# A change to a kernel

A Trainium2 kernel in Tile for eight cores. Each change is traced through the code before it is run; then its result is given, and at the end why.

## The inputs

From the reference program:

~~~python
kernel_name = 'mk_xattn_ffn_d1_seqx_r4_90013c'
~~~

The reference program's inputs, by name, type and shape, before any split over the cores:

~~~text
x: bfloat16 [4, 512, 512]
fside_BxS2xS2_0: bfloat16 [4, 512, 512]
ctx_1024: bfloat16 [4, 512, 256]
L0_ffn_gate_w: bfloat16 [8, 512]
L0_ffn_w1: bfloat16 [8, 512, 2048]
L0_ffn_b1: bfloat16 [8, 2048]
L0_ffn_w2: bfloat16 [8, 2048, 512]
L0_ffn_b2: bfloat16 [8, 512]
~~~

## The kernel

This version passes the check below.

~~~python
import concourse.bass as bass
import concourse.tile as tile
from concourse import mybir
from concourse.libnrt import CoreAddress, get_dma_mask_from_physical
from concourse.libnrt_rust import logical_to_physical_core_id
BF = mybir.dt.bfloat16
F16 = mybir.dt.float16
F32 = mybir.dt.float32
U32 = mybir.dt.uint32
U16 = mybir.dt.uint16
ALU = mybir.AluOpType
ACTF = mybir.ActivationFunctionType
AX = mybir.AxisListType
RND = 1536.0
EPS = 1e-6
LN_EPS = 1e-5
QMAX = 127.0
GROUPS = [list(range(8))]
PRE = 768
def input_shard_spec():
    return {
        "x": (("core_a", "core_b"), "hbm", None),
        "fside_BxS2xS2_0": (("core_a", "core_b"), None, None),
        "ctx_1024": (("core_a", "core_b"), None, None),
    }
def kernel(tc, ins, outs):
    nc = tc.nc
    x, guw, dw_in = ins["x"], ins["fside_BxS2xS2_0"], ins["ctx_1024"]
    gate_w, w1, b1, w2, b2 = (ins["L0_ffn_" + n] for n in ("gate_w", "w1", "b1", "w2", "b2"))
    out = outs[0]
    out_rows = out[:, :, :].rearrange("b s d -> (b s) d")
    V, S, G, PE = nc.vector, nc.scalar, nc.gpsimd, nc.tensor
    with tc.sbuf_pool(name="sb", bufs=1) as sb, tc.psum_pool(name="ps", bufs=7) as pp, \
            tc.psum_pool(name="pq", bufs=1) as pq:
        def T(shape, dt, name):
            return sb.tile(shape, dt, name=name)
        def P(shape, dt, name):
            return pp.tile(shape, dt, name=name, tag="ps")
        ident = T([128, 128], BF, "ident")
        identh = T([128, 128], F16, "identh")
        ones = T([128, 128], BF, "ones")
        xt = T([128, 2, 512], BF, "xt")
        w2s = [T([128, 16, 512], BF, f"w2s{k}") for k in range(2)]
        w = w2s[1][:, 0:4, :]
        wab = w2s[1][:, 4:8, :]
        wT = w2s[1][:, 8:12, :]
        dw = T([128, 4, 256], BF, "dw")
        gw = T([8, 512], BF, "gw")
        b1r = T([128, 128], BF, "b1r")
        w1p = T([128, 8, 4, PRE], BF, "w1p")
        gat = [T([128, 8, 512], BF, f"gat{t}") for t in range(2)]
        axp = T([128, 4], F32, "axp")
        amp = T([128, 2], F32, "amp")
        lgall = T([1, 8, 8], F32, "lgall")
        epsb = T([128, 1], F32, "epsb")
        dum = T([128, 1], F32, "dum")
        wrm = T([128, 512], BF, "wrm")
        wps = [pq.tile([128, 512], F32, name="wps", tag="pq")]
        def warm(n, cols=256):
            for _ in range(n):
                PE.matmul(wps[0][:, 0:cols], ones[:], wrm[:, 0:cols], start=True, stop=True)
        def dummy(func):
            S.activation(dum[:], epsb[:], func)
        with tc.manual_schedule():
            xr = x[0].rearrange("(t p) d -> p t d", p=128)
            wr = guw[0].rearrange("(k p j) d -> k p j d", k=2, p=128)
            nc.sync.dma_start(out=xt[:, 0, :], in_=xr[:, 0, :])
            nc.sync.dma_start(out=xt[:, 1, :], in_=xr[:, 1, :])
            for k in range(2):
                nc.sync.dma_start(out=w[:, 2 * k:2 * k + 2, :], in_=wr[k])
            nc.sync.dma_start(out=dw[:], in_=dw_in[0].rearrange("(t p) d -> p t d", p=128))
            nc.sync.dma_start(out=gw[:], in_=gate_w[:, :])
            nc.sync.dma_start(out=b1r[:], in_=b1[:, :].rearrange("e (t p) -> (e t) p", p=128))
            G.memset(ident[:], 0.0)
            G.affine_select(out=ident[:], in_=ident[:], compare_op=ALU.not_equal, fill=1.0, base=0,
                            pattern=[[-1, 128]], channel_multiplier=1)
            V.memset(epsb[:], LN_EPS)
            V.memset(ones[:], 1.0)
            V.memset(wrm[:], 1.0)
            dummy(ACTF.Sqrt)
        with tc.collective(replica_groups=GROUPS, sems=7,
                           shared_outs=[axp[:], amp[:], lgall[:], gat[0][:], gat[1][:]]) as cc, tc.manual_schedule():
            G.memset(gat[0][:], 0.0)
            G.memset(gat[1][:, 0:4, :], 0.0)
            V.tensor_copy(identh[:], ident[:])
            xn = T([128, 2, 512], BF, "xn")
            st = T([128, 2, 6], F32, "st")
            mv = T([128, 2, 2], F32, "mv")
            sd = T([128, 2], F32, "sd")
            rs = T([128, 2], F32, "rs")
            xnT = T([128, 2, 4, 128], BF, "xnT")
            amx = T([128, 2, 4], BF, "amx")
            axo = T([128, 4], F32, "axo")
            ptx = []
            def xtrans(t):
                ps = P([128, 4, 128], BF, f"ptx{t}")
                for c in range(4):
                    PE.transpose(ps[:, c, :], xn[:, t, c * 128:(c + 1) * 128], ident[:])
                ptx.append(ps)
            ptw = {}
            def wtrans(c):
                ps = P([128, 4, 128], BF, f"wt{c}")
                for t in range(4):
                    PE.transpose(ps[:, t, :], w[:, t, c * 128:(c + 1) * 128], ident[:])
                ptw[c] = ps
            def norm(dst, src, mvt, rst, t):
                V.tensor_scalar(dst[:, t, :], src[:, t, :], mvt[:, t, 0:1], rst[:, t:t + 1], ALU.subtract, ALU.mult)
            V.bn_stats(st[:, 0, :], xt[:, 0, :])
            V.bn_aggr(mv[:, 0, :], st[:, 0, :])
            S.activation(sd[:, 0:1], mv[:, 0, 1:2], ACTF.Sqrt, bias=epsb[:])
            V.bn_stats(st[:, 1, :], xt[:, 1, :])
            V.reciprocal(rs[:, 0:1], sd[:, 0:1])
            V.bn_aggr(mv[:, 1, :], st[:, 1, :])
            S.activation(wab[:, 0, :], w[:, 0, :], ACTF.Abs)
            S.activation(sd[:, 1:2], mv[:, 1, 1:2], ACTF.Sqrt, bias=epsb[:])
            norm(xn, xt, mv, rs, 0)
            V.reciprocal(rs[:, 1:2], sd[:, 1:2])
            norm(xn, xt, mv, rs, 1)
            aw = T([128, 4], F32, "aw")
            adw = T([128, 2], F32, "adw")
            adh = T([128, 2, 2], F32, "adh")
            dwT = T([128, 2, 512], BF, "dwT")
            ptd = []
            def dtr(c):
                if c == 0:
                    ps = P([128, 4, 128], BF, "dwt0")
                else:
                    ps = pq.tile([128, 4, 128], BF, name="dwt1", tag="pq")
                for t in range(4):
                    PE.transpose(ps[:, t, :], dw[:, t, :].rearrange("p (i j) -> p j i", j=2)[:, c, :], ident[:])
                ptd.append(ps)
            def xcopy(t):
                S.copy(xnT[:, t, :, :], ptx[t][:])
            def wcopy(c):
                S.copy(wT[:, c, :], ptw[c][:].rearrange("p t o -> p (t o)"))
            def maxrow(dst, src):
                V.tensor_reduce(dst, src, AX.X, ALU.max, apply_absolute_value=True)
            def absT(src, n, name):
                ps = P([128, n, 128], BF, name)
                for c in range(n):
                    PE.transpose(ps[:, c, :], src(c), ident[:])
                return ps
            for t in range(1, 4):
                S.activation(wab[:, t, :], w[:, t, :], ACTF.Abs)
            def swap(mine, theirs, sem):
                incs = set()
                for arm in tc.SwitchCoreId([mybir.EngineType.Pool], n=128):
                    r = arm.logical % 8
                    p = logical_to_physical_core_id(arm.logical - r + (r ^ 1), arm.node_id_4)
                    dst = CoreAddress.from_physical(p)
                    mask = get_dma_mask_from_physical(arm.pa.phys, p)
                    incs.add(mask.bit_count())
                    incs.add(get_dma_mask_from_physical(p, arm.pa.phys).bit_count())
                    cc.remote_dma(theirs[:], mine[:], remote_sem=sem, pid=dst.pnc, routing_id=dst.rid, dma_engine_mask=mask)
                assert len(incs) == 1
                return incs.pop()
            warm(8, 512)
            xtrans(0)
            wtrans(0)
            xtrans(1)
            wtrans(1)
            dtr(0)
            wcopy(0)
            for t in range(2):
                maxrow(amx[:, t, :], ptx[t][:])
            V.tensor_tensor(wab[:, 0:2, :], wab[:, 0:2, :], wab[:, 2:4, :], ALU.max)
            axr = T([128, 4], F32, "axr")
            V.scalar_tensor_tensor(axo[:], amx[:, 0, :], EPS, amx[:, 1, :], ALU.max, ALU.max)
            V.tensor_tensor(wab[:, 0, :], wab[:, 0, :], wab[:, 1, :], ALU.max)
            V.reciprocal(axr[:], axo[:])
            incx = swap(axr, axp, cc.sems[6])
            def preload(lo, hi, e0, e1):
                V.memset(w1p[:, e0:e1, 0, lo:lo + 1], 0.0)
                for e in range(e0, e1):
                    nc.sync.dma_start(out=w1p[:, e, :, lo:hi], in_=w1[e, :, lo:hi].rearrange("(c p) f -> p c f", p=128))
            preload(0, 256, 0, 8)
            preload(256, PRE, 0, 3)
            xcopy(0)
            wcopy(1)
            xcopy(1)
            S.copy(dwT[:, 0, :], ptd[0][:].rearrange("p t o -> p (t o)"))
            pwa = absT(lambda c: wab[:, 0, c * 128:(c + 1) * 128], 4, "pwa")
            for c in range(2, 4):
                wtrans(c)
            wcopy(2)
            V.tensor_reduce(aw[:], pwa[:], AX.X, ALU.max)
            def diag_s(dst, sc_, c):
                V.tensor_scalar(dst[:, c, :], ident[:], sc_[:, c:c + 1], None, ALU.mult)
            def diag_si(dst, sc_, c):
                V.tensor_scalar(dst[:, c, :], ident[:], sc_[:, c:c + 1], 1.0 / EPS, ALU.mult, ALU.min)
            q1 = T([128, 4], F32, "q1")
            r1 = T([128, 4], F32, "r1")
            s1 = T([128, 4], F32, "s1")
            s1i = T([128, 4], F32, "s1i")
            ds1 = T([128, 4, 128], BF, "ds1")
            ds1i = T([128, 4, 128], BF, "ds1i")
            cc.wait_inc(cc.sems[6], incx, acquire=[axp[:]])
            V.tensor_tensor(q1[:], axp[:], axr[:], ALU.min)
            V.scalar_tensor_tensor(r1[:], aw[:], EPS, q1[:], ALU.max, ALU.mult)
            S.activation(s1i[:], r1[:], ACTF.Sqrt)
            wcopy(3)
            dummy(ACTF.Silu)
            maxrow(adh[:, 0, 0:1], dwT[:, 0, 0:256])
            V.reciprocal(s1[:], s1i[:])
            for c in range(4):
                diag_si(ds1i, s1i, c)
            V.tensor_scalar(s1[:], s1[:], EPS, None, ALU.max)
            G.tensor_scalar(ds1[:, 3, :], ident[:], s1[:, 3:4], None, ALU.mult)
            for c in range(3):
                diag_s(ds1, s1, c)
            warm(4)
            wxn = {}
            def scaled(name, lhs, dsx, nch):
                ps = P([128, nch * 128], F32, name)
                for c in range(nch):
                    PE.matmul(ps[:, c * 128:(c + 1) * 128], lhs(c), dsx[:, c, :], start=True, stop=True)
                wxn[name] = ps
            rm = T([128, 6], F32, "rm")
            sc = T([128, 6], BF, "sc")
            scf = T([128, 6], F32, "scf")
            mm = T([128, 6], F32, "mm")
            qn = T([128, 6, 512], F16, "qn")
            xq = T([128, 4, 256], BF, "xq")
            wq = T([128, 4, 512], BF, "wq")
            order = [("x", 0, 0), ("x", 1, 1), ("w", 0, 2), ("w", 2, 3), ("w", 1, 4), ("w", 3, 5)]
            def lhs_of(kind, t):
                if kind == "x":
                    return lambda c: xnT[:, t, c, :]
                return lambda c: wT[:, c, t * 128:(t + 1) * 128]
            for kind, t, i in order:
                scaled(f"ws{i}", lhs_of(kind, t), ds1 if kind == "w" else ds1i, 4)
            def red(i):
                V.tensor_reduce(rm[:, i:i + 1], wxn[f"ws{i}"][:], AX.X, ALU.max, apply_absolute_value=True)
            def mkscale(i, n=2):
                V.tensor_scalar(sc[:, i:i + n], rm[:, i:i + n], EPS, 1.0 / QMAX, ALU.max, ALU.mult)
            def mkm(i, n=2):
                V.reciprocal(mm[:, i:i + n], sc[:, i:i + n])
                G.tensor_copy(scf[:, i:i + n], sc[:, i:i + n])
            def quant(i):
                S.activation(qn[:, i, :], wxn[f"ws{i}"][:], ACTF.Copy, bias=RND, scale=mm[:, i:i + 1])
            tp = {}
            def qtrans(i):
                ps = P([128, 4, 128], F16, f"qt{i}")
                for c in range(4):
                    PE.transpose(ps[:, c, :], qn[:, i, c * 128:(c + 1) * 128], identh[:])
                tp[i] = ps
            def qevac(i, dst, t):
                V.tensor_scalar(dst[:, :, t * 128:(t + 1) * 128], tp[i][:], RND, None, ALU.subtract)
            xd = T([128, 2, 512], BF, "xd")
            tx = {}
            def xdeq(t):
                V.tensor_scalar(xd[:, t, :], qn[:, t, :], RND, scf[:, t:t + 1], ALU.subtract, ALU.mult)
            def xqtrans(t):
                ps = P([128, 4, 128], BF, f"xqt{t}")
                for c in range(4):
                    PE.transpose(ps[:, c, :], xd[:, t, c * 128:(c + 1) * 128], ident[:])
                tx[t] = ps
            def xevac(t):
                V.tensor_copy(xq[:, :, t * 128:(t + 1) * 128], tx[t][:])
            junk = T([128, 2, 512], BF, "junk")
            wsa = T([128, 3, 512], BF, "wsa")
            def abs_(i):
                S.activation(wsa[:, i - 2, :], wxn[f"ws{i}"][:], ACTF.Abs)
            def max_(i):
                V.tensor_scalar(junk[:, i % 2, :], wsa[:, i - 2, :], 0.0, None, ALU.max, ALU.max, accum_out=rm[:, i:i + 1])
            for i in range(2, 5):
                abs_(i)
            red(0); red(1); mkscale(0)
            max_(2)
            mkm(0)
            quant(0); quant(1)
            warm(14)
            max_(3)
            mkscale(2)
            max_(4)
            mkm(2)
            quant(2); quant(3)
            mkscale(4, 1)
            xdeq(0)
            xqtrans(0)
            mkm(4, 1)
            quant(4)
            red(5)
            xdeq(1)
            qtrans(2)
            xqtrans(1)
            mkscale(5, 1)
            xevac(0)
            mkm(5, 1)
            quant(5)
            G.memset(gat[1][:, 4:8, :], 0.0)
            qevac(2, wq, 0)
            xevac(1)
            qtrans(3)
            qevac(3, wq, 2)
            hps = {}
            def half(j, k):
                hp = P([128, 256], F32, f"hp{j}{k}")
                o = j + 2 * k
                hps[j, k] = hp
                for t in range(2 if o == 0 else 1):
                    ts = slice(t * 128, (t + 1) * 128) if o == 0 else slice(0, 256)
                    for c in range(4):
                        PE.matmul(hp[:, ts], wq[:, c, o * 128:(o + 1) * 128], xq[:, c, ts], start=(c == 0), stop=(c == 3))
                    if o == 0 and t == 0:
                        qtrans(4)
            dtr(1)
            S.activation(wsa[:, 0, :], ptd[1][:].rearrange("p t o -> p (t o)"), ACTF.Abs)
            half(0, 0)
            qtrans(5)
            half(0, 1)
            adwe = T([128, 2], F32, "adwe")
            radw = T([128, 2], F32, "radw")
            qevac(4, wq, 1)
            maxrow(adh[:, 1, 0:1], dwT[:, 0, 256:512])
            qevac(5, wq, 3)
            half(1, 0)
            half(1, 1)
            aT = T([128, 2, 256], BF, "aT")
            sil = T([128, 2, 256], BF, "sil")
            amo = T([128, 2], F32, "amo")
            amoe = T([128, 2], F32, "amoe")
            for j in range(2):
                S.activation(sil[:, j, :], hps[j, 0][:], ACTF.Silu, scale=scf[:, 2 + 2 * j:3 + 2 * j])
                if j == 0:
                    S.copy(dwT[:, 1, :], ptd[1][:].rearrange("p t o -> p (t o)"))
                V.scalar_tensor_tensor(aT[:, j, :], hps[j, 1][:], scf[:, 3 + 2 * j:4 + 2 * j], sil[:, j, :],
                                       ALU.mult, ALU.mult)
                if j == 0:
                    V.scalar_tensor_tensor(adwe[:, 0:1], adh[:, 0, 0:1], EPS, adh[:, 1, 0:1], ALU.max, ALU.max)
                maxrow(amo[:, j:j + 1], aT[:, j, :])
                if j == 0:
                    V.tensor_scalar(junk[:, 0, :], wsa[:, 0, :], EPS, None, ALU.max, ALU.max, accum_out=adwe[:, 1:2])
            wps[0] = pq.tile([128, 512], F32, name="wps2", tag="pq")
            warm(7)
            dummy(ACTF.Sqrt)
            inc = swap(amo, amp, cc.sems[0])
            gp = P([128, 4, 8], BF, "gp")
            for c in range(4):
                PE.transpose(gp[:, c, :], gw[:, c * 128:(c + 1) * 128], ident[0:8, 0:8])
            gT = T([128, 4, 8], BF, "gT")
            gTf = T([128, 4, 8], F32, "gTf")
            b1p = P([128, 128], BF, "b1p")
            PE.transpose(b1p[:], b1r[:], ident[:])
            b1T = T([128, 8, 16], F32, "b1T")
            warm(4)
            V.reciprocal(radw[:], adwe[:])
            V.tensor_scalar(adwe[:], adwe[:], EPS * EPS, EPS, ALU.mult, ALU.max)
            V.tensor_tensor(amoe[:], adwe[:], amo[:], ALU.max)
            cc.wait_inc(cc.sems[0], inc, acquire=[amp[:]])
            q2 = T([128, 2], F32, "q2")
            s2 = T([128, 2], F32, "s2")
            s2i = T([128, 2], F32, "s2i")
            ds2 = T([128, 2, 128], BF, "ds2")
            ds2i = T([128, 2, 128], BF, "ds2i")
            for c in range(2):
                V.scalar_tensor_tensor(q2[:, c:c + 1], amp[:, c:c + 1], amoe[:, c:c + 1], radw[:, c:c + 1], ALU.max, ALU.mult)
            S.activation(s2[:], q2[:], ACTF.Sqrt)
            preload(256, PRE, 3, 8)
            S.activation(ds2[:, 1, :], ident[:], ACTF.Copy, scale=s2[:, 1:2])
            diag_s(ds2, s2, 0)
            V.reciprocal(s2i[:], s2[:])
            for c in range(2):
                diag_s(ds2i, s2i, c)
            S.copy(dum[0:1, :], gat[0][0:1, 0, 0:1])
            S.copy(dum[0:1, :], gat[1][0:1, 0, 0:1])
            S.copy(gT[:], gp[:])
            S.copy(gTf[:], gp[:])
            S.copy(b1T[:].rearrange("p e t -> p (e t)"), b1p[:])
            warm(3)
            rm2 = T([128, 6], F32, "rm2")
            sc2 = T([128, 6], BF, "sc2")
            scf2 = T([128, 6], F32, "scf2")
            mm2 = T([128, 6], F32, "mm2")
            qn2 = qn[:, :, 0:256]
            aq = T([128, 2, 256], BF, "aq")
            dq = T([128, 2, 512], BF, "dq")
            p2 = {}
            def scaled2(i0, lhs, dsx):
                ps = P([128, 2, 256], F32, f"w2s_{i0}")
                for k in range(2):
                    for c in range(2):
                        PE.matmul(ps[:, k, c * 128:(c + 1) * 128], lhs(k, c), dsx[:, c, :], start=True, stop=True)
                p2[i0] = ps
            def red2(i0):
                V.tensor_reduce(rm2[:, i0:i0 + 2], p2[i0][:], AX.X, ALU.max, apply_absolute_value=True)
            def mkscale2(i0, n):
                V.tensor_scalar(sc2[:, i0:i0 + n], rm2[:, i0:i0 + n], EPS, 1.0 / QMAX, ALU.max, ALU.mult)
            def mkm2(i0, n):
                V.reciprocal(mm2[:, i0:i0 + n], sc2[:, i0:i0 + n])
                G.tensor_copy(scf2[:, i0:i0 + n], sc2[:, i0:i0 + n])
            def quant2(i0):
                for k in range(2):
                    S.activation(qn2[:, i0 + k, :], p2[i0][:, k, :], ACTF.Copy, bias=RND, scale=mm2[:, i0 + k:i0 + k + 1])
            adqn = T([128, 2, 256], BF, "adqn")
            def adeq(k):
                V.tensor_scalar(adqn[:, k, :], qn2[:, k, :], RND, scf2[:, k:k + 1], ALU.subtract, ALU.mult)
            def atrans(k):
                ps = P([128, 2, 128], BF, f"a2t_{k}")
                for c in range(2):
                    PE.transpose(ps[:, c, :], adqn[:, k, c * 128:(c + 1) * 128], ident[:])
                V.tensor_copy(aq[:, :, k * 128:(k + 1) * 128], ps[:])
            scaled2(2, lambda k, c: dwT[:, c, k * 128:(k + 1) * 128], ds2)
            scaled2(4, lambda k, c: dwT[:, c, (k + 2) * 128:(k + 3) * 128], ds2)
            scaled2(0, lambda k, c: aT[:, c, k * 128:(k + 1) * 128], ds2i)
            yp0 = P([128, 512], F32, "yp0")
            yp1 = [P([128, 256], F32, f"yp1{h}") for h in range(2)]
            PE.matmul(yp0[:], ident[:], xt[:, 0, :], start=True, stop=False)
            for h in range(2):
                PE.matmul(yp1[h][:], ident[:], xt[:, 1, h * 256:(h + 1) * 256], start=True, stop=False)
            dqn = T([128, 4, 256], BF, "dqn")
            def ddeq(k):
                V.tensor_scalar(dqn[:, k, :], qn2[:, 2 + k, :], RND, scf2[:, 2 + k:3 + k], ALU.subtract, ALU.mult)
            def dtrans(k0):
                ps = P([128, 2, 2, 128], BF, f"dqt_{k0}")
                for k in range(2):
                    for c in range(2):
                        PE.transpose(ps[:, c, k, :], dqn[:, k0 + k, c * 128:(c + 1) * 128], ident[:])
                dtp[k0] = ps
            dtp = {}
            def devac(eng, k0):
                op = eng.copy if eng is S else eng.tensor_copy
                op(dq[:, :, k0 * 128:k0 * 128 + 256], dtp[k0][:].rearrange("p c k o -> p c (k o)"))
            ws2a = wsa
            def abs2(i0, b):
                S.activation(ws2a[:, b, :], p2[i0][:].rearrange("p k n -> p (k n)"), ACTF.Abs)
            def max2(i0, b, k):
                V.tensor_scalar(junk[:, k, 0:256], ws2a[:, b, k * 256:k * 256 + 256], 0.0, None, ALU.max, ALU.max,
                                accum_out=rm2[:, i0 + k:i0 + k + 1])
            red2(2)
            abs2(4, 0)
            abs2(0, 1)
            mkscale2(2, 2)
            mkm2(2, 2)
            quant2(2)
            max2(4, 0, 0)
            max2(4, 0, 1)
            mkscale2(4, 2)
            max2(0, 1, 0)
            mkm2(4, 2)
            quant2(4)
            max2(0, 1, 1)
            ddeq(0)
            mkscale2(0, 2)
            ddeq(1)
            mkm2(0, 2)
            quant2(0)
            ddeq(2)
            ddeq(3)
            warm(14)
            dtrans(0)
            dtrans(2)
            adeq(0)
            devac(V, 0)
            devac(S, 2)
            adeq(1)
            atrans(0)
            atrans(1)
            x1 = T([128, 2, 512], F32, "x1")
            st2 = T([128, 3, 6], F32, "st2")
            mv2 = T([128, 2, 2], F32, "mv2")
            sd2 = T([128, 2], F32, "sd2")
            rs2 = T([128, 2], F32, "rs2")
            xn2 = T([128, 2, 512], BF, "xn2")
            for j in range(2):
                PE.matmul(yp0[:], aq[:, j, 0:128], dq[:, j, :], start=False, stop=(j == 1))
            for h in range(2):
                for j in range(2):
                    PE.matmul(yp1[h][:], aq[:, j, 128:256], dq[:, j, h * 256:(h + 1) * 256], start=False, stop=(j == 1))
            x1b = T([128, 512], BF, "x1b")
            wrm2 = T([128, 8], BF, "wrm2")
            nmb = T([128, 1], BF, "nmb")
            rsb = T([128, 1], BF, "rsb")
            V.bn_stats(st2[:, 0, :], yp0[:])
            for h in range(2):
                S.copy(x1[:, 1, h * 256:(h + 1) * 256], yp1[h][:])
            S.copy(x1[:, 0, :], yp0[:])
            V.bn_stats(st2[:, 1, :], x1[:, 1, 0:256])
            G.tensor_copy(x1b[:], x1[:, 1, :])
            V.bn_aggr(mv2[:, 0, :], st2[:, 0, :])
            S.activation(sd2[:, 0:1], mv2[:, 0, 1:2], ACTF.Sqrt, bias=epsb[:])
            V.bn_stats(st2[:, 2, :], x1[:, 1, 256:512])
            V.bn_aggr(mv2[:, 1, :], st2[:, 1:3, :])
            V.reciprocal(rs2[:, 0:1], sd2[:, 0:1])
            V.memset(wrm2[:], 1.0)
            S.activation(sd2[:, 1:2], mv2[:, 1, 1:2], ACTF.Sqrt, bias=epsb[:])
            G.tensor_scalar(nmb[:], mv2[:, 1, 0:1], -1.0, None, ALU.mult)
            def norm2(t):
                norm(xn2, x1, mv2, rs2, t)
            norm2(0)
            with nc.allow_low_precision(reason="column sums for the router, rounded like xn2"):
                V.reciprocal(rsb[:], sd2[:, 1:2])
            V.reciprocal(rs2[:, 1:2], sd2[:, 1:2])
            dummy(ACTF.Gelu_apprx_tanh)
            PE.matmul(wps[0][:, 0:8], ones[:], wrm2[:], start=True, stop=True)
            warm(2)
            warm(1, 128)
            xsp = P([128, 4], F32, "xsp")
            for c in range(4):
                cs = slice(c * 128, (c + 1) * 128)
                PE.matmul(xsp[:, c:c + 1], xn2[:, 0, cs], ones[:, 0:1], start=True, stop=False)
                PE.matmul(xsp[:, c:c + 1], nmb[:].to_broadcast([128, 128]), rsb[:], start=False, stop=False)
                PE.matmul(xsp[:, c:c + 1], x1b[:, cs], rsb[:], start=False, stop=True)
            xs = T([128, 4], F32, "xs")
            V.tensor_copy(xs[:], xsp[:])
            norm2(1)
            xn2T = T([128, 4, 256], BF, "xn2T")
            x2t = [P([128, 2, 256], BF, f"x2t{i}") for i in range(2)]
            def x2trans(t, c):
                PE.transpose(x2t[c // 2][:, c % 2, t * 128:(t + 1) * 128], xn2[:, t, c * 128:(c + 1) * 128], ident[:])
            for c in range(3):
                x2trans(0, c)
            lp = P([1, 8], F32, "lp")
            for c in range(4):
                PE.matmul(lp[:], xs[:, c:c + 1], gTf[:, c, :], start=(c == 0), stop=(c == 3))
            lr = T([1, 8], F32, "lr")
            V.tensor_copy(lr[:], lp[:])
            inc = cc.remote_dma_broadcast_einops(lgall[:], lr[:], remote_sem=cc.sems[1], repeat="R p f -> S p R f")
            def touch(lo, cols):
                for e in range(8):
                    PE.matmul(wps[0][:, 0:cols], w1p[:, e, 0, lo:lo + 128], wrm[:, 0:cols], start=True, stop=True)
            x2trans(0, 3)
            warm(1, 192)
            x2trans(1, 0)
            x2trans(1, 1)
            V.tensor_copy(xn2T[:, 0:2, :], x2t[0][:])
            x2trans(1, 2)
            x2trans(1, 3)
            S.copy(xn2T[:, 2:4, :], x2t[1][:])
            touch(0, 128)
            touch(256, 64)
            Lp = P([128, 2, 8], F32, "Lp")
            for t in range(2):
                for c in range(4):
                    PE.matmul(Lp[:, t, :], xn2T[:, c, t * 128:(t + 1) * 128], gT[:, c, :], start=(c == 0), stop=(c == 3))
            cc.wait_inc(cc.sems[1], inc, acquire=[lgall[:]])
            lsum = T([1, 8], F32, "lsum")
            V.tensor_reduce(lsum[:], lgall[:].rearrange("p r e -> p e r"), AX.X, ALU.add)
            top = T([1, 8], F32, "top")
            V.max(top[:], lsum[:])
            idx = T([1, 8], U32, "idx")
            V.max_index(idx[:], top[:], lsum[:])
            first = [PRE, 0]
            w1s = [T([128, 4, 2048 - first[k]], BF, f"w1s{k}") for k in range(2)]
            b2s = T([128, 2, 512], BF, "b2s")
            b1s = T([128, 2, 16], F32, "b1s")
            ls = T([128, 2, 2], F32, "ls")
            es = []
            ep = []
            ev = []
            def load(eng, k):
                return eng.value_load(idx[0:1, k:k + 1], min_val=0, max_val=7)
            for k in range(2):
                es.append(load(nc.sync, k))
                src = w1[bass.ds(es[k], 1), :, :].rearrange("e (c p) f -> p (e c) f", p=128)
                cuts = [PRE, 1024, 1280, 1664, 2048] if k == 0 else [0, 512, 1024, 1536, 2048]
                for lo, hi in zip(cuts, cuts[1:]):
                    nc.sync.dma_start(out=w1s[k][:, :, lo - first[k]:hi - first[k]], in_=src[:, :, lo:hi])
                ev.append(load(nc.vector, k))
                V.tensor_copy(b1s[:, k, :], b1T[:, bass.ds(ev[k], 1), :].rearrange("p e t -> p (e t)"))
            for k in range(2):
                nc.sync.dma_start(out=b2s[:, k, :], in_=b2[bass.ds(es[k], 1), :].to_broadcast([128, 512]))
                src = w2[bass.ds(es[k], 1), :, :].rearrange("e (t p) d -> p (e t) d", p=128)
                for q in range(4):
                    nc.sync.dma_start(out=w2s[k][:, q * 4:(q + 1) * 4, :], in_=src[:, q * 4:(q + 1) * 4, :])
            hT = [T([128, 16, 256], BF, f"hT{k}") for k in range(2)]
            def hid(k, f):
                ps = P([128, 256], F32, f"fh{k}_{f}")
                for c in range(4):
                    if f * 128 < first[k]:
                        lhs = w1p[:, bass.ds(ep[k], 1), c, f * 128:(f + 1) * 128].rearrange("p e f -> p (e f)")
                    else:
                        lhs = w1s[k][:, c, f * 128 - first[k]:f * 128 - first[k] + 128]
                    PE.matmul(ps[:], lhs, xn2T[:, c, :], start=(c == 0), stop=(c == 3))
                S.activation(hT[k][:, f, :], ps[:], ACTF.Gelu_apprx_tanh, bias=b1s[:, k, f:f + 1])
            ep.append(load(nc.tensor, 0))
            for f in range(7):
                hid(0, f)
            L = T([128, 2, 8], F32, "L")
            V.tensor_copy(L[:], Lp[:])
            for k in range(2):
                V.tensor_copy(ls[:, :, k:k + 1], L[:, :, bass.ds(ev[k], 1)])
            for f in range(7, 16):
                hid(0, f)
            for f in range(16):
                hid(1, f)
            mx = T([128, 2], F32, "mx")
            V.tensor_tensor(mx[:], ls[:, :, 0], ls[:, :, 1], ALU.max)
            df = T([128, 2, 2], F32, "df")
            for k in range(2):
                V.tensor_tensor(df[:, :, k], ls[:, :, k], mx[:], ALU.subtract)
            ex = T([128, 2, 2], F32, "ex")
            S.activation(ex[:], df[:], ACTF.Exp)
            sm = T([128, 2], F32, "sm")
            V.tensor_tensor(sm[:], ex[:, :, 0], ex[:, :, 1], ALU.add)
            V.reciprocal(sm[:], sm[:])
            rw = T([128, 2, 2], F32, "rw")
            for k in range(2):
                V.tensor_tensor(rw[:, :, k], ex[:, :, k], sm[:], ALU.mult)
            for t in range(2):
                for k in range(2):
                    V.scalar_tensor_tensor(x1[:, t, :], b2s[:, k, :], rw[:, t, k:k + 1], x1[:, t, :], ALU.mult, ALU.add)
            fin = [T([128, 512], BF, f"fin{t}") for t in range(2)]
            acc = [T([128, 512], F32, f"acc{t}") for t in range(2)]
            ov = out_rows.rearrange("(r t p) d -> t p r d", t=2, p=128)
            def store(t, lo, hi):
                nc.sync.dma_start(out=ov[t][:, 0:1, lo:hi], in_=fin[t][:, lo:hi].rearrange("p (o d) -> p o d", o=1))
                nc.sync.dma_start(out=ov[t][:, 1:8, lo:hi], in_=gat[t][:, 1:8, lo:hi])
            def send(i, t, lo, hi, stored):
                for arm in tc.SwitchCoreId([mybir.EngineType.Pool, mybir.EngineType.SP], n=128):
                    r = arm.logical % 8
                    base = arm.logical - r
                    p0 = logical_to_physical_core_id(base, arm.node_id_4)
                    if r == 0:
                        total = 0
                        for q in range(1, 8):
                            pq_ = logical_to_physical_core_id(base + q, arm.node_id_4)
                            total += get_dma_mask_from_physical(pq_, p0).bit_count()
                        cc.wait_inc(cc.sems[2 + i], total, acquire=[gat[t][:, :, lo:hi]])
                        if stored:
                            store(t, *stored)
                    else:
                        dst = CoreAddress.from_physical(p0)
                        cc.remote_dma(gat[t][:, r, lo:hi], fin[t][:, lo:hi], remote_sem=cc.sems[2 + i], pid=dst.pnc,
                                      routing_id=dst.rid, dma_engine_mask=get_dma_mask_from_physical(arm.pa.phys, p0))
            def down(k, t, lo, hi):
                ps = P([128, hi - lo], F32, f"fy{k}{t}{lo}")
                for f in range(16):
                    PE.matmul(ps[:], hT[k][:, f, t * 128:(t + 1) * 128], w2s[k][:, f, lo:hi], start=(f == 0), stop=(f == 15))
                base, dst = (x1[:, t, lo:hi], acc[t]) if k == 0 else (acc[t][:, lo:hi], fin[t])
                V.scalar_tensor_tensor(dst[:, lo:hi], ps[:], rw[:, t, k:k + 1], base, ALU.mult, ALU.add)
            down(0, 0, 0, 512)
            down(0, 1, 0, 256)
            down(1, 0, 0, 512)
            send(0, 0, 0, 512, (0, 512))
            down(1, 1, 0, 256)
            send(1, 1, 0, 256, (0, 256))
            down(0, 1, 256, 384)
            down(1, 1, 256, 384)
            send(2, 1, 256, 384, None)
            down(0, 1, 384, 512)
            down(1, 1, 384, 512)
            send(3, 1, 384, 512, (256, 512))
~~~

## The check

Each version is built for the chip and then run in the instruction-level simulator with its race detector on. The run must end, and the outputs must be finite and agree with the reference within bounds. A version can fail by a data race, a semaphore race, a deadlock, NaN or inf, wrong values, a read of memory that it has not written, or a refusal by the build. The simulator fills memory that was never written with NaN and refuses most reads of bytes that still belong to an earlier tile. Tile gives a tile its slot at its first write; tiles of one tag take their slots in the order in which the code first writes them, while other ready work may be reordered; a deadlock over slots is found when the kernel is built.

## Change 1, to the kernel above

~~~diff
--- before.py
+++ after.py
@@ -44,12 +44,14 @@
         w = w2s[1][:, 0:4, :]
         wab = w2s[1][:, 4:8, :]
         wT = w2s[1][:, 8:12, :]
-        dw = T([128, 4, 256], BF, "dw")
+        dw = T([128, 2, 4, 128], BF, "dw")
         gw = T([8, 512], BF, "gw")
         b1r = T([128, 128], BF, "b1r")
         w1p = T([128, 8, 4, PRE], BF, "w1p")
         gat = [T([128, 8, 512], BF, f"gat{t}") for t in range(2)]
-        axp = T([128, 4], F32, "axp")
+        axp = T([128, 8], F32, "axp")
+        wm = [T([128, 514], BF, f"wm{k}") for k in range(2)]
+        wv = [T([128, 514], BF, f"wv{k}") for k in range(2)]
         amp = T([128, 2], F32, "amp")
         lgall = T([1, 8, 8], F32, "lgall")
         epsb = T([128, 1], F32, "epsb")
@@ -63,12 +65,14 @@
             S.activation(dum[:], epsb[:], func)
         with tc.manual_schedule():
             xr = x[0].rearrange("(t p) d -> p t d", p=128)
-            wr = guw[0].rearrange("(k p j) d -> k p j d", k=2, p=128)
             nc.sync.dma_start(out=xt[:, 0, :], in_=xr[:, 0, :])
             nc.sync.dma_start(out=xt[:, 1, :], in_=xr[:, 1, :])
-            for k in range(2):
-                nc.sync.dma_start(out=w[:, 2 * k:2 * k + 2, :], in_=wr[k])
-            nc.sync.dma_start(out=dw[:], in_=dw_in[0].rearrange("(t p) d -> p t d", p=128))
+            h = nc.sync.partition_id() % 2
+            wr = guw[0].rearrange("(k h p) d -> h p k d", k=2, h=2)
+            nc.sync.dma_start(out=w[:, 0:2, :], in_=wr[bass.ds(h, 1)].rearrange("h p k d -> p (h k) d"))
+            dr = dw_in[0].rearrange("(t p) (h i) -> h p t i", p=128, h=2)
+            for c, hc in enumerate((h, 1 - h)):
+                nc.sync.dma_start(out=dw[:, c, :, :], in_=dr[bass.ds(hc, 1)].rearrange("h p t i -> p (h t) i"))
             nc.sync.dma_start(out=gw[:], in_=gate_w[:, :])
             nc.sync.dma_start(out=b1r[:], in_=b1[:, :].rearrange("e (t p) -> (e t) p", p=128))
             G.memset(ident[:], 0.0)
@@ -78,8 +82,8 @@
             V.memset(ones[:], 1.0)
             V.memset(wrm[:], 1.0)
             dummy(ACTF.Sqrt)
-        with tc.collective(replica_groups=GROUPS, sems=7,
-                           shared_outs=[axp[:], amp[:], lgall[:], gat[0][:], gat[1][:]]) as cc, tc.manual_schedule():
+        with tc.collective(replica_groups=GROUPS, sems=9,
+                           shared_outs=[axp[:], amp[:], wv[0][:], wv[1][:], lgall[:], gat[0][:], gat[1][:]]) as cc, tc.manual_schedule():
             G.memset(gat[0][:], 0.0)
             G.memset(gat[1][:, 0:4, :], 0.0)
             V.tensor_copy(identh[:], ident[:])
@@ -98,11 +102,12 @@
                     PE.transpose(ps[:, c, :], xn[:, t, c * 128:(c + 1) * 128], ident[:])
                 ptx.append(ps)
             ptw = {}
-            def wtrans(c):
-                ps = P([128, 4, 128], BF, f"wt{c}")
-                for t in range(4):
-                    PE.transpose(ps[:, t, :], w[:, t, c * 128:(c + 1) * 128], ident[:])
-                ptw[c] = ps
+            def wtrans(q):
+                ps = P([128, 2, 2, 128], BF, f"wt{q}")
+                for c in range(2):
+                    for t in range(2):
+                        PE.transpose(ps[:, c, t, :], w[:, t, (2 * q + c) * 128:(2 * q + c + 1) * 128], ident[:])
+                ptw[q] = ps
             def norm(dst, src, mvt, rst, t):
                 V.tensor_scalar(dst[:, t, :], src[:, t, :], mvt[:, t, 0:1], rst[:, t:t + 1], ALU.subtract, ALU.mult)
             V.bn_stats(st[:, 0, :], xt[:, 0, :])
@@ -127,12 +132,12 @@
                 else:
                     ps = pq.tile([128, 4, 128], BF, name="dwt1", tag="pq")
                 for t in range(4):
-                    PE.transpose(ps[:, t, :], dw[:, t, :].rearrange("p (i j) -> p j i", j=2)[:, c, :], ident[:])
+                    PE.transpose(ps[:, t, :], dw[:, c, t, :], ident[:])
                 ptd.append(ps)
             def xcopy(t):
                 S.copy(xnT[:, t, :, :], ptx[t][:])
-            def wcopy(c):
-                S.copy(wT[:, c, :], ptw[c][:].rearrange("p t o -> p (t o)"))
+            def wcopy(q):
+                S.copy(wT[:, 2 * q:2 * q + 2, 0:256], ptw[q][:].rearrange("p c t o -> p c (t o)"))
             def maxrow(dst, src):
                 V.tensor_reduce(dst, src, AX.X, ALU.max, apply_absolute_value=True)
             def absT(src, n, name):
@@ -140,7 +145,7 @@
                 for c in range(n):
                     PE.transpose(ps[:, c, :], src(c), ident[:])
                 return ps
-            for t in range(1, 4):
+            for t in range(1, 2):
                 S.activation(wab[:, t, :], w[:, t, :], ACTF.Abs)
             def swap(mine, theirs, sem):
                 incs = set()
@@ -159,16 +164,18 @@
             wtrans(0)
             xtrans(1)
             wtrans(1)
+            ex = T([128, 8], F32, "ex1")
+            V.tensor_tensor(wab[:, 0, :], wab[:, 0, :], wab[:, 1, :], ALU.max)
+            pwa = absT(lambda c: wab[:, 0, c * 128:(c + 1) * 128], 4, "pwa")
             dtr(0)
             wcopy(0)
             for t in range(2):
                 maxrow(amx[:, t, :], ptx[t][:])
-            V.tensor_tensor(wab[:, 0:2, :], wab[:, 0:2, :], wab[:, 2:4, :], ALU.max)
-            axr = T([128, 4], F32, "axr")
-            V.scalar_tensor_tensor(axo[:], amx[:, 0, :], EPS, amx[:, 1, :], ALU.max, ALU.max)
-            V.tensor_tensor(wab[:, 0, :], wab[:, 0, :], wab[:, 1, :], ALU.max)
-            V.reciprocal(axr[:], axo[:])
-            incx = swap(axr, axp, cc.sems[6])
+            V.tensor_reduce(aw[:], pwa[:], AX.X, ALU.max)
+            V.scalar_tensor_tensor(ex[:, 0:4], amx[:, 0, :], EPS, amx[:, 1, :], ALU.max, ALU.max)
+            V.tensor_scalar(aw[:], aw[:], EPS, None, ALU.max)
+            V.reciprocal(ex[:, 4:8], aw[:])
+            incx = swap(ex, axp, cc.sems[6])
             def preload(lo, hi, e0, e1):
                 V.memset(w1p[:, e0:e1, 0, lo:lo + 1], 0.0)
                 for e in range(e0, e1):
@@ -179,35 +186,28 @@
             wcopy(1)
             xcopy(1)
             S.copy(dwT[:, 0, :], ptd[0][:].rearrange("p t o -> p (t o)"))
-            pwa = absT(lambda c: wab[:, 0, c * 128:(c + 1) * 128], 4, "pwa")
-            for c in range(2, 4):
-                wtrans(c)
-            wcopy(2)
-            V.tensor_reduce(aw[:], pwa[:], AX.X, ALU.max)
             def diag_s(dst, sc_, c):
                 V.tensor_scalar(dst[:, c, :], ident[:], sc_[:, c:c + 1], None, ALU.mult)
-            def diag_si(dst, sc_, c):
-                V.tensor_scalar(dst[:, c, :], ident[:], sc_[:, c:c + 1], 1.0 / EPS, ALU.mult, ALU.min)
-            q1 = T([128, 4], F32, "q1")
+            q1 = T([128, 8], F32, "q1")
             r1 = T([128, 4], F32, "r1")
             s1 = T([128, 4], F32, "s1")
             s1i = T([128, 4], F32, "s1i")
             ds1 = T([128, 4, 128], BF, "ds1")
             ds1i = T([128, 4, 128], BF, "ds1i")
             cc.wait_inc(cc.sems[6], incx, acquire=[axp[:]])
-            V.tensor_tensor(q1[:], axp[:], axr[:], ALU.min)
-            V.scalar_tensor_tensor(r1[:], aw[:], EPS, q1[:], ALU.max, ALU.mult)
-            S.activation(s1i[:], r1[:], ACTF.Sqrt)
-            wcopy(3)
+            V.tensor_tensor(q1[:, 0:4], axp[:, 0:4], ex[:, 0:4], ALU.max)
+            V.tensor_tensor(q1[:, 4:8], axp[:, 4:8], ex[:, 4:8], ALU.min)
+            V.tensor_tensor(r1[:], q1[:, 0:4], q1[:, 4:8], ALU.mult)
+            S.activation(s1[:], r1[:], ACTF.Sqrt)
             dummy(ACTF.Silu)
             maxrow(adh[:, 0, 0:1], dwT[:, 0, 0:256])
-            V.reciprocal(s1[:], s1i[:])
-            for c in range(4):
-                diag_si(ds1i, s1i, c)
             V.tensor_scalar(s1[:], s1[:], EPS, None, ALU.max)
             G.tensor_scalar(ds1[:, 3, :], ident[:], s1[:, 3:4], None, ALU.mult)
             for c in range(3):
                 diag_s(ds1, s1, c)
+            V.reciprocal(s1i[:], s1[:])
+            for c in range(4):
+                diag_s(ds1i, s1i, c)
             warm(4)
             wxn = {}
             def scaled(name, lhs, dsx, nch):
@@ -215,14 +215,14 @@
                 for c in range(nch):
                     PE.matmul(ps[:, c * 128:(c + 1) * 128], lhs(c), dsx[:, c, :], start=True, stop=True)
                 wxn[name] = ps
-            rm = T([128, 6], F32, "rm")
-            sc = T([128, 6], BF, "sc")
-            scf = T([128, 6], F32, "scf")
-            mm = T([128, 6], F32, "mm")
+            rm = T([128, 4], F32, "rm")
+            sc = T([128, 4], BF, "sc")
+            scf = T([128, 4], F32, "scf")
+            scv = T([128, 2], F32, "scv")
+            mm = T([128, 4], F32, "mm")
             qn = T([128, 6, 512], F16, "qn")
             xq = T([128, 4, 256], BF, "xq")
-            wq = T([128, 4, 512], BF, "wq")
-            order = [("x", 0, 0), ("x", 1, 1), ("w", 0, 2), ("w", 2, 3), ("w", 1, 4), ("w", 3, 5)]
+            order = [("w", 0, 0), ("w", 1, 1), ("x", 0, 2), ("x", 1, 3)]
             def lhs_of(kind, t):
                 if kind == "x":
                     return lambda c: xnT[:, t, c, :]
@@ -244,12 +244,14 @@
                 for c in range(4):
                     PE.transpose(ps[:, c, :], qn[:, i, c * 128:(c + 1) * 128], identh[:])
                 tp[i] = ps
-            def qevac(i, dst, t):
-                V.tensor_scalar(dst[:, :, t * 128:(t + 1) * 128], tp[i][:], RND, None, ALU.subtract)
+            def msg(m):
+                return m[:, 0:512].rearrange("p (c o) -> p c o", c=4)
+            def qevac(k):
+                V.tensor_scalar(msg(wm[k]), tp[k][:], RND, None, ALU.subtract)
             xd = T([128, 2, 512], BF, "xd")
             tx = {}
             def xdeq(t):
-                V.tensor_scalar(xd[:, t, :], qn[:, t, :], RND, scf[:, t:t + 1], ALU.subtract, ALU.mult)
+                V.tensor_scalar(xd[:, t, :], qn[:, 2 + t, :], RND, scf[:, 2 + t:3 + t], ALU.subtract, ALU.mult)
             def xqtrans(t):
                 ps = P([128, 4, 128], BF, f"xqt{t}")
                 for c in range(4):
@@ -259,61 +261,59 @@
                 V.tensor_copy(xq[:, :, t * 128:(t + 1) * 128], tx[t][:])
             junk = T([128, 2, 512], BF, "junk")
             wsa = T([128, 3, 512], BF, "wsa")
-            def abs_(i):
-                S.activation(wsa[:, i - 2, :], wxn[f"ws{i}"][:], ACTF.Abs)
-            def max_(i):
-                V.tensor_scalar(junk[:, i % 2, :], wsa[:, i - 2, :], 0.0, None, ALU.max, ALU.max, accum_out=rm[:, i:i + 1])
-            for i in range(2, 5):
-                abs_(i)
-            red(0); red(1); mkscale(0)
-            max_(2)
-            mkm(0)
-            quant(0); quant(1)
-            warm(14)
-            max_(3)
-            mkscale(2)
-            max_(4)
-            mkm(2)
-            quant(2); quant(3)
-            mkscale(4, 1)
-            xdeq(0)
-            xqtrans(0)
-            mkm(4, 1)
-            quant(4)
-            red(5)
-            xdeq(1)
-            qtrans(2)
-            xqtrans(1)
-            mkscale(5, 1)
-            xevac(0)
-            mkm(5, 1)
-            quant(5)
-            G.memset(gat[1][:, 4:8, :], 0.0)
-            qevac(2, wq, 0)
-            xevac(1)
-            qtrans(3)
-            qevac(3, wq, 2)
+            def abs_(i, b):
+                S.activation(wsa[:, b, :], wxn[f"ws{i}"][:], ACTF.Abs)
+            def max_(i, b):
+                V.tensor_scalar(junk[:, i % 2, :], wsa[:, b, :], 0.0, None, ALU.max, ALU.max, accum_out=rm[:, i:i + 1])
             hps = {}
             def half(j, k):
                 hp = P([128, 256], F32, f"hp{j}{k}")
-                o = j + 2 * k
                 hps[j, k] = hp
-                for t in range(2 if o == 0 else 1):
-                    ts = slice(t * 128, (t + 1) * 128) if o == 0 else slice(0, 256)
-                    for c in range(4):
-                        PE.matmul(hp[:, ts], wq[:, c, o * 128:(o + 1) * 128], xq[:, c, ts], start=(c == 0), stop=(c == 3))
-                    if o == 0 and t == 0:
-                        qtrans(4)
+                src = msg((wm, wv)[j][k])
+                for c in range(4):
+                    PE.matmul(hp[:], src[:, c, :], xq[:, c, :], start=(c == 0), stop=(c == 3))
+            red(0)
+            abs_(1, 1)
+            mkscale(0, 1)
+            abs_(3, 2)
+            mkm(0, 1)
+            G.tensor_copy(wm[0][:, 512:513], sc[:, 0:1])
+            quant(0)
+            max_(1, 1)
+            mkscale(1, 1)
+            red(2)
+            mkm(1, 1)
+            G.tensor_copy(wm[1][:, 512:513], sc[:, 1:2])
+            quant(1)
+            max_(3, 2)
+            mkscale(2, 2)
+            warm(10)
+            qtrans(0)
+            qevac(0)
+            incw = [swap(wm[0], wv[0], cc.sems[7])]
+            mkm(2, 2)
+            quant(2)
+            quant(3)
+            qtrans(1)
+            qevac(1)
+            incw.append(swap(wm[1], wv[1], cc.sems[8]))
+            G.memset(gat[1][:, 4:8, :], 0.0)
+            maxrow(adh[:, 1, 0:1], dwT[:, 0, 256:512])
+            xdeq(0)
+            xqtrans(0)
+            xevac(0)
+            xdeq(1)
+            xqtrans(1)
             dtr(1)
             S.activation(wsa[:, 0, :], ptd[1][:].rearrange("p t o -> p (t o)"), ACTF.Abs)
-            half(0, 0)
-            qtrans(5)
-            half(0, 1)
+            xevac(1)
             adwe = T([128, 2], F32, "adwe")
             radw = T([128, 2], F32, "radw")
-            qevac(4, wq, 1)
-            maxrow(adh[:, 1, 0:1], dwT[:, 0, 256:512])
-            qevac(5, wq, 3)
+            half(0, 0)
+            half(0, 1)
+            for k in range(2):
+                cc.wait_inc(cc.sems[7 + k], incw[k], acquire=[wv[k][:]])
+                G.tensor_copy(scv[:, k:k + 1], wv[k][:, 512:513])
             half(1, 0)
             half(1, 1)
             aT = T([128, 2, 256], BF, "aT")
@@ -321,10 +321,10 @@
             amo = T([128, 2], F32, "amo")
             amoe = T([128, 2], F32, "amoe")
             for j in range(2):
-                S.activation(sil[:, j, :], hps[j, 0][:], ACTF.Silu, scale=scf[:, 2 + 2 * j:3 + 2 * j])
+                S.activation(sil[:, j, :], hps[j, 0][:], ACTF.Silu, scale=(scf, scv)[j][:, 0:1])
                 if j == 0:
                     S.copy(dwT[:, 1, :], ptd[1][:].rearrange("p t o -> p (t o)"))
-                V.scalar_tensor_tensor(aT[:, j, :], hps[j, 1][:], scf[:, 3 + 2 * j:4 + 2 * j], sil[:, j, :],
+                V.scalar_tensor_tensor(aT[:, j, :], hps[j, 1][:], (scf, scv)[j][:, 1:2], sil[:, j, :],
                                        ALU.mult, ALU.mult)
                 if j == 0:
                     V.scalar_tensor_tensor(adwe[:, 0:1], adh[:, 0, 0:1], EPS, adh[:, 1, 0:1], ALU.max, ALU.max)
@@ -354,7 +354,7 @@
             ds2 = T([128, 2, 128], BF, "ds2")
             ds2i = T([128, 2, 128], BF, "ds2i")
             for c in range(2):
-                V.scalar_tensor_tensor(q2[:, c:c + 1], amp[:, c:c + 1], amoe[:, c:c + 1], radw[:, c:c + 1], ALU.max, ALU.mult)
+                V.scalar_tensor_tensor(q2[:, c:c + 1], amp[:, 1 - c:2 - c], amoe[:, c:c + 1], radw[:, c:c + 1], ALU.max, ALU.mult)
             S.activation(s2[:], q2[:], ACTF.Sqrt)
             preload(256, PRE, 3, 8)
             S.activation(ds2[:, 1, :], ident[:], ACTF.Copy, scale=s2[:, 1:2])
~~~

### Trace

1. Hunks in order.
   - `dw` becomes [128,2,4,128]; `axp` has 8 columns; `wm[k]` and `wv[k]`, [128,514] bf16, are new.
   - The loads of `w` and `dw` take a half chosen by `h = nc.sync.partition_id() % 2`.
   - `sems=9`; `wv` joins `shared_outs`.
   - `wtrans`/`wcopy` handle two tiles per call.
   - The abs loop shrinks to t=1. `pwa` moves before the swap. `ex` [128,8] replaces `axr` as the message.
   - `s1` is now the root and `s1i` its reciprocal; `diag_si` goes.
   - `order` has four entries; `wq` goes; `rm`, `sc`, `scf`, `mm` have 4 columns; `scv` is new.
   - Two swaps carry `wm` to `wv` on sems 7 and 8; `half` reads `wm` or `wv`.
   - `q2` reads `amp[:, 1 - c:2 - c]`.

2. Loads. `"(k h p) d -> h p k d"` on 512 rows gives [2,128,2,512]; after `ds(h, 1)` and the merge, [128,2,512] matches `w[:, 0:2, :]`. Row k*256+h*128+p lands at slot k, so slot 0 is gate and slot 1 up. `dr` is [2,128,4,128]; its slice [128,4,128] fits `dw[:, c, :, :]`, with c=0 own half and c=1 the other. `h` and `1 - h` lie in 0..1. The later `for h in range(2)` rebinds the name after its last use.

3. Do both cores of a pair hold the same `guw`? `x` is also split over "hbm", while `guw` and `ctx_1024` are split over (core_a, core_b) only. A pair sharing an hbm therefore has one weight and two halves of the sequence, which fits the `r ^ 1` exchange of the old code. That the parity of `partition_id` follows `arm.logical` is not printed; opposite parities within a pair are enough.

4. Scale. `ex[:, 0:4]` is the row maximum of x floored at EPS and `ex[:, 4:8]` is 1/max(aw, EPS). With max on the first four and min on the last four, `r1` = ax/aw over the pair, and `s1` is its root. The old `s1i` was the root of aw/ax and `s1` its reciprocal, so the meaning is kept. Both cores get the same `s1`, which the shared quantised weights need. `aw` covers both halves through the exchange. All eight columns of `ex` are written before `swap(ex, axp, ...)`. This closes.

5. Shapes. `wcopy(q)` writes `wT[:, 2q:2q+2, 0:256]`; q=0 and q=1 fill c=0..3, and `lhs_of("w", t)` with t=0,1 reads columns 0..255 only. `wab` rows 0 and 1 are both written before the max. `dtr(c)` transposes [128 out, 128 in] for t=0..3. Nothing unwritten is read here.

6. PSUM tag "ps", 7 slots, in first-write order: ptx0, wt0, ptx1, wt1, pwa, dwt0, ws0, then ws1, ws2, ws3, qt0, qt1, xqt0, xqt1, hp00, hp01, hp10, hp11, gp. Does any old tile wait for a reader behind the tile seven places later? ws1 is last read by `quant(1)`, ws2 by `quant(2)`, ws3 by `quant(3)`, qt0 by `qevac(0)`; all are issued before that later tile and need nothing from it. From hp01 on the tail is the former one. Tag "pq": `warm(10)` precedes `dtr(1)`, and `wps2` comes after the readers of dwt1. No cycle.

7. Engine order. ScalarE: abs 1, abs 3, `quant(0)`, `quant(1)`, `quant(2)`, `quant(3)`. VectorE: `red(0)`, `mkscale(0, 1)`, `mkm`, `max_(1, 1)`, and so on. Each operand comes from an earlier line. GpSimd sends `wm[0]` after `qevac(0)`; each core sends both messages before either wait, so no mutual wait arises. GpSimd touches no PSUM: its new copies read `sc` and `wv`.

8. Semaphores. Sems 0, 1, 2..5, 6, 7, 8 make nine. Each of 7 and 8 takes one remote DMA and has one `wait_inc` of the same count. `wv` has no other writer, and its readers come after `acquire=[wv[k][:]]`. This closes.

9. Values after the exchange. `msg(wm[k])[:, c, :]` is [d, o], legal as stationary; `half(j, k)` starts at c=0. For j=0 the scales are `scf` 0 and 1, for j=1 `scv` 0 and 1. `xdeq` uses slot 2+t of `qn` and `scf`. The partner's own half is this core's second, so `amp[:, 1 - c:2 - c]` is right, and `dwT` follows the same order.

10. Who writes every byte of `wm[k]` before the send? `qevac(k)` writes columns 0..511 through `msg`. `G.tensor_copy(wm[0][:, 512:513], sc[:, 0:1])` writes column 512, and likewise for `wm[1]`. Column 513 has no writer: no memset names `wm`. Yet `swap` issues `cc.remote_dma(theirs[:], mine[:], ...)`, covering all 514 columns. So on every core each of the 128 partitions gives 2 bytes never written, which the simulator holds as NaN.

11. Does that NaN reach a result? `msg` stops at 511 and the scale copy reads 512, so column 513 of `wv` is never consumed. The outputs stay finite. The DMA read itself is nevertheless of unwritten memory, and the check lists such a read as a failure. Whether a plain copy is tested for this is not on the printed lines.

12. Space. `wm` and `wv` add about 4.1 KiB per partition and `wq` frees 4 KiB; the growth is small.

13. Weighing. Layout, scale, slots, semaphores and pair order all close. The one open point is column 513 of `wm`, read by both weight swaps on every schedule with no writer. The forecast is a refusal on a never-written read; the doubt is that the bytes are only copied and never used, in which case the version would pass.

Verdict before the run: it reads memory that it has not written, or goes out of bounds (chance of passing: 45 in 100).

### Result

The version read memory that it had not written, or went out of bounds.

~~~text
concourse.bass_interp.WorkerFailure: Worker process crashed during simulation: 1 (exit code 1), 2 (exit code 1), 3 (exit code 1), 4 (exit code 1), 5 (exit code 1), 6 (exit code 1), 7 (exit code 1), 8 (exit code 1)
Worker 1 raised RuntimeError: Attempt to read data for sbuf tensor wm0_116 (id: 19) accessed memory that's partially uninitialized
(The other workers' errors are in this exception's `raised`, and on stderr.)
~~~

## Trying a fix

Step 10 found this fault: `wm0_116` is `wm[0]`, whose column 513 has no writer while `swap(wm[0], wv[0], cc.sems[7])` reads all 514 columns, hence "partially uninitialized" on all eight workers. `wm[1]` has the same gap. One early memset of each column supplies the bytes.

~~~diff
--- before.py
+++ after.py
@@ -82,4 +82,6 @@
             V.memset(ones[:], 1.0)
             V.memset(wrm[:], 1.0)
+            for k in range(2):
+                V.memset(wm[k][:, 513:514], 0.0)
             dummy(ACTF.Sqrt)
         with tc.collective(replica_groups=GROUPS, sems=9,
~~~

With column 513 of both messages set before the collective opens, `qevac` and the scale copy supply the other 513 columns, so each weight swap reads written bytes only. No tile, slot or semaphore count is added. What remains is everything after the first weight swap, which the crash may have hidden: the arrival in `wv`, the pair's half order and the accuracy. The trace closes these, so the doubt is modest. Chance of passing: 84 in 100.

The patched version passed the check.

The run confirms that writing column 513 of `wm[0]` and `wm[1]` before the swaps is enough for the check; it was not run on a chip. The memsets cure the unwritten read and give up nothing of the change. Sending only the 513 used columns would be another place to mend; it was not tried. The cause puts "partially uninitialized" on "all eight workers": all eight crashed, but the printed text is worker 1's.

## Why change 1 failed

The rule comes from the check and the message: the source of a DMA counts as a read, over its whole access pattern, even where the bytes are only forwarded. Before the change each swap sent a tile with no pad: `V.reciprocal(axr[:], axo[:])` filled `axr`, and two `maxrow` calls filled `amo`. By the code, a chip would copy two stray bytes per partition and ignore them; not run on a chip.

The trace in hindsight. The forecast named the right failure. Step 10 decided it. Step 11 left open whether a plain copy is tested for unwritten bytes; the result settles that it is. The first-write order of step 6 and the nine semaphores of step 8 agree with the code. Step 3 rested partly on a line that is not printed, the relation of `partition_id` to `arm.logical`; the patched version keeps those loads and passes, which supports it in the simulator. The run of the patched version showed no second fault.

To carry over. When a message tile is padded beyond its payload and sent whole, compare the columns its writers cover with the source slice of the DMA; the simulator counts the pad as read even if no receiver uses it.
